# A change to a kernel

A Trainium2 kernel in Tile for eight cores. Each change is traced through the code before it is run; then its result is given, and at the end why.

## The inputs

From the reference program:

~~~python
kernel_name = 'mk_pixart_resid_d1_seqx_r2_bda9a6'
~~~

The reference program's inputs, by name, type and shape, before any split over the cores:

~~~text
x: bfloat16 [4, 1024, 512]
cond_1024: bfloat16 [4, 512]
ctx_1024: bfloat16 [4, 1024, 512]
L0_xcond_q_mu: bfloat16 [1, 1, 512]
L0_xcond_q_logsig: bfloat16 [1, 1, 512]
L0_xcond_lnkv_g: bfloat16 [512]
L0_xcond_lnkv_b: bfloat16 [512]
L0_xcond_lnq_g: bfloat16 [512]
L0_xcond_lnq_b: bfloat16 [512]
L0_xcond_lnm_g: bfloat16 [512]
L0_xcond_lnm_b: bfloat16 [512]
L0_xcond_lnp_g: bfloat16 [512]
L0_xcond_lnp_b: bfloat16 [512]
L0_xcond_wk: bfloat16 [512, 512]
L0_xcond_bk: bfloat16 [512]
L0_xcond_wv: bfloat16 [512, 512]
L0_xcond_bv: bfloat16 [512]
L0_xcond_wq: bfloat16 [512, 512]
L0_xcond_bq: bfloat16 [512]
L0_xcond_wu: bfloat16 [512, 512]
L0_xcond_bu: bfloat16 [512]
L0_xcond_w1: bfloat16 [512, 512]
L0_xcond_b1: bfloat16 [512]
L0_xcond_w2: bfloat16 [512, 512]
L0_xcond_b2: bfloat16 [512]
L0_ffn_w_router: bfloat16 [512]
L0_ffn_W_qkv: bfloat16 [1536, 512]
L0_ffn_W_out: bfloat16 [512, 512]
L0_ffn_g1: bfloat16 [512]
L0_ffn_g2: bfloat16 [512]
L0_ffn_W1: bfloat16 [1365, 512]
L0_ffn_W2: bfloat16 [1365, 512]
L0_ffn_W3: bfloat16 [512, 1365]
~~~

## The kernel

This version passes the check below. Parts that the changes do not touch are left out, as marked.

~~~python
import numpy as np
import ml_dtypes
from concourse import mybir, bass
from concourse.libnrt import TRN2_NUM_CORES_PER_NODE, PhysicalAddress, get_dma_mask_from_physical, logical_to_physical_core_id
from concourse.kernels.custom_comms.operand import DstId, remote_transfer
F32 = mybir.dt.float32
BF = mybir.dt.bfloat16
F16 = mybir.dt.float16
U32 = mybir.dt.uint32
A = mybir.AluOpType
AF = mybir.ActivationFunctionType
AX = mybir.AxisListType.X
NODE = TRN2_NUM_CORES_PER_NODE
LN_EPS = 1e-5
RMS_EPS = 1e-6
SC = float(np.float32(512.0 ** 0.5))
E_LOG = float(14 * np.log(2.0))
VS = float(2.0 ** 14)
EPS_A = 1e-8
NEG = -30000.0
def input_shard_spec():
    ab = ("core_a", "core_b")
    full = ("core_a", "core_b", "hbm")
    return {
        "x": (ab, "hbm", None),
        "cond_1024": (ab, None),
        "ctx_1024": (ab, None, None),
        "L0_ffn_W_qkv": (full, None),
        "L0_ffn_W_out": (full, None),
        "L0_ffn_W3": (full, None),
    }
def _tables():
    p = np.arange(128)
    cols = []
    tie = []
# ... lines 36 to 39 left out
        for kb in range(4):
# ... lines 41 to 50 left out
        for kb in range(4):
# ... lines 52 to 55 left out
    return np.stack(cols), np.stack(tie)
def p2p(tc, cc, plan, after=None):
    for arm in tc.SwitchCoreId([mybir.EngineType.Pool], n=NODE):
        lg = arm.logical
        r = lg % 8
        taken = 0
        tr = []
        for src, dst, tgt, n, sem in plan(r):
            pd = logical_to_physical_core_id(lg - r + tgt, arm.node_id_4, trn_type="TRN2")
            free = get_dma_mask_from_physical(arm.pa.phys, pd) & ~taken
            mine = [e for e in range(16) if free >> e & 1][:n]
            assert len(mine) == n
            m = sum(1 << e for e in mine)
            taken |= m
            pa = PhysicalAddress.from_phys(pd)
            tr.append(remote_transfer(dst_ids=[DstId(rid=pa.rid, pnc=pa.pnc)], dma_engine_mask=m,
                                      remote_sem=sem.sem, src=src, dst=dst))
        cc.remote_dma_fused(tr)
        if after is not None and r == 0:
            after()
def kernel(tc, ins, outs):
    nc = tc.nc
    out = outs[0]
    V, S, G, PE = nc.vector, nc.scalar, nc.gpsimd, nc.tensor
    X = {k.replace("L0_xcond_", "").replace("L0_ffn_", "f_"): v for k, v in ins.items()}
    groups = [list(range(8))]
    tcols, ttie = _tables()
    tab = nc.inline_tensor(tcols, name="core_cols")
    tabt = nc.inline_tensor(ttie.astype(ml_dtypes.bfloat16), name="core_tie")
    ident = nc.inline_tensor(np.eye(128, dtype=np.float32), name="ident_f32")
    trin = nc.inline_tensor(np.where(np.arange(128)[None, :] <= np.arange(128)[:, None], 0.0, NEG).astype(ml_dtypes.bfloat16), name="tri_bf16")
    zeros = nc.inline_tensor(np.zeros((1, 7 * 2048), ml_dtypes.bfloat16), name="zeros")
    pid = nc.sync.partition_id()
    with tc.sbuf_pool(name="const", bufs=1) as cp, \
# ... lines 90 to 98 left out
        def C(shape, dt, name):
            return cp.tile(shape, dt, name=name)
        def CA(shape, dt, name):
            return ap.tile(shape, dt, name=name)
        def CB(shape, dt, name):
            return bp.tile(shape, dt, name=name)
        def pa(name="pa"):
            return psA.tile([128, 512], F32, name=name, tag="pa")
        def row(n):
            return X[n].rearrange("(o d) -> o d", o=1)
        cur = [C]
        def bc(name, src, pool=None):
            t = (pool or cur[0])([128, 512], BF, "bc_" + name)
            nc.sync.dma_start(out=t[:], in_=src.broadcast_to([128, 512]))
            return t
        cb = CA([128, 8, 512], BF, "cb")
        wkT = ap.tile([128, 4, 512], BF, name="wkT", tag="wkT")
# ... lines 116 to 119 left out
        idf = C([128, 128], F32, "idf")
        tcl = C([128, 280], F32, "tcl")
        rows = CA([32, 128], BF, "rows")
        w1 = CB([128, 4, 512], BF, "w1")
        w2 = CB([128, 4, 512], BF, "w2")
        sq_ = C([128, 4, 192], BF, "sq_")
        so_ = C([128, 4, 64], BF, "so_")
        s1_ = C([128, 4, 160], BF, "s1_")
        s2_ = C([128, 4, 160], BF, "s2_")
        s3_ = C([128, 10, 64], BF, "s3_")
        tlA = wp.tile([85, 2, 512], BF, name="tlA", tag="s2")
# ... lines 131 to 165 left out
        nc.sync.dma_start(out=t3in[:], in_=X["f_W3"][:, 1280:1365])
        nc.sync.dma_start(out=mask[:, 0:128], in_=trin[:, :])
        fidx = C([128, 8], F32, "fidx")
        mhalf = C([128, 8], F32, "mhalf")
        V.memset(mhalf[:], -0.5)
        ones16 = C([128, 2], F16, "ones16")
# ... lines 172 to 174 left out
        onesf = C([128, 128], F32, "onesf")
        V.memset(onesf[:], 1.0)
        id16 = C([128, 128], F16, "id16")
# ... lines 178 to 180 left out
        def pt_tile():
            return psT.tile([128, 2, 4, 128], F16, name="PT", tag="PT")
        def rstd(ve, name):
            rs = sp.tile([128, 1], F32, name="rs" + name, tag="rs")
            G.tensor_tensor(rs[:], ve, mhalf[:, 0:1], op=A.pow)
            return rs
        def bn_ln(src, name):
            st = sp.tile([128, 6], F32, name="st" + name, tag="st")
            V.bn_stats(st[:], src)
            mv = sp.tile([128, 2], F32, name="mv" + name, tag="mv")
            V.bn_aggr(mv[:], st[:])
            ve = sp.tile([128, 1], F32, name="ve" + name, tag="ve")
            V.tensor_scalar(ve[:], mv[:, 1:2], LN_EPS, None, op0=A.add)
            return mv[:, 0:1], rstd(ve[:], name)
        def sq_ln(src, ssum, name, want_var=False):
            nm = sp.tile([128, 2], F32, name="nm" + name, tag="nm")
            V.tensor_scalar(nm[:, 0:1], ssum, -1.0 / 512, None, op0=A.mult)
            ss = sp.tile([128, 1], F32, name="ssq" + name, tag="ssq")
            jk = wp.tile([128, 512], BF, name="jk", tag="jk")
            S.activation(jk[:], src, AF.Square, bias=nm[:, 0:1], accum_out=ss[:])
            ve = sp.tile([128, 1], F32, name="ve" + name, tag="ve")
            V.tensor_scalar(ve[:], ss[:], 1.0 / 512, LN_EPS, op0=A.mult, op1=A.add)
            return nm[:, 0:1], rstd(ve[:], name), ss
        def transpose_to(src16, dst_ap, name, eng):
            PT = pt_tile()
            for c in range(4):
                PE.transpose(PT[:, 0, c, :], src16[:, c * 128:(c + 1) * 128], id16[:])
            if eng == "v":
                V.tensor_copy(dst_ap, PT[:, 0])
            else:
                S.copy(dst_ap, PT[:, 0])
        zT = [CB([128, 4, 256], F16, "zT%d" % g) for g in range(2)]
        slots = [CB([128, 512], F32, "slots%d" % kb) for kb in range(4)]
        def make_z(kb, ssum, eng):
            nm, rs, _ = sq_ln(slots[kb][:], ssum, "z")
            z = wp.tile([128, 512], F16, name="z", tag="z")
            V.tensor_scalar(z[:], slots[kb][:], nm, rs[:], op0=A.add, op1=A.mult)
            g, kl = kb // 2, kb % 2
            transpose_to(z, zT[g][:, :, kl * 128:(kl + 1) * 128], "z", eng)
        warm = sp.tile([128, 1], F32, name="warm", tag="warm")
        S.activation(warm[:], mhalf[:, 0:1], AF.Exp)
        pcol = psD.tile([128, 32], BF, name="pcol", tag="dn")
# ... lines 223 to 231 left out
        N16 = ap.tile([128, 4, 512], F16, name="N16", tag="wkT")
        def fold(dst, lT, r):
            for i in range(4):
                p = pa("fold")
                for c in range(4):
                    PE.matmul(p[:], lhsT=lT[:, c, i * 128:(i + 1) * 128], rhs=r[:, c, :], start=c == 0, stop=c == 3)
                S.copy(dst[:, i, :], p[:])
        xinT = CA([128, 4, 1024], F16, "xinT")
        def ctx_ln(pr):
            xp = psA.tile([128, 4, 2, 128], F16, name="xp", tag="pa")
            for i in range(2):
                nb = 2 * pr + i
                mu, rs = bn_ln(cb[:, nb, :], "c")
                xz = wp.tile([128, 512], F16, name="xz", tag="z1")
# ... lines 246 to 259 left out
        pbk = psD.tile([128, 8], F32, name="pbk", tag="dn")
# ... lines 261 to 265 left out
        KT = CB([128, 4, 1024], F16, "KT")
        Vp = CB([128, 8, 512], F16, "Vp")
        def kproj(q):
            for j in range(4):
                p = pa("pj")
                for c in range(4):
                    PE.matmul(p[:], lhsT=M16[:, c, j * 128:(j + 1) * 128], rhs=xinT[:, c, q * 512:(q + 1) * 512], start=c == 0, stop=c == 3)
                V.tensor_scalar(KT[:, j, q * 512:(q + 1) * 512], p[:], bK[:, j:j + 1], col["lnq_g"][:, j:j + 1], op0=A.add, op1=A.mult)
        els = CA([128, 512], F32, "els")
        S.activation(els[:], q_ls[:], AF.Exp)
        def slot_init(kb):
            mu, rs = bn_ln(xb[:, kb, :], "x")
            t = wp.tile([128, 512], F32, name="t", tag="t")
            V.scalar_tensor_tensor(t[:], xb[:, kb, :], mu, els[:], op0=A.subtract, op1=A.mult)
            ssum = sp.tile([128, 1], F32, name="ssum", tag="ssum")
            V.scalar_tensor_tensor(slots[kb][:], t[:], rs[:], q_mu[:], op0=A.mult, op1=A.add, accum_out=ssum[:])
            make_z(kb, ssum[:], "s")
# ... lines 283 to 289 left out
        SX = [[C([128, 2, 2, 2, 4], F32, "SX%d%d" % (it, q)) for q in range(2)] for it in range(3)]
        scx = C([128, 2, 4], F32, "scx")
        hrcv = C([128, 4, 256], F16, "hrcv")
        rrcv = C([128, 1040], F16, "rrcv")
        dum = C([128, 2], F32, "dum")
        V.memset(dum[:], 0.0)
        E = [CB([128, 8, 256], F16, "E%d" % g) for g in range(2)]
        z1T = [CB([128, 2, 4, 128], F16, "z1T%d" % g) for g in range(4)]
# ... lines 298 to 302 left out
        t3s = C([85, 64], BF, "t3s")
        def pair(cc, src, dst, n, k):
            p2p(tc, cc, lambda r: [(src, dst, r ^ 1, n, cc.sems[k])])
            cc.wait_inc(cc.sems[k], n, acquire=[dst])
        def logits(it, g, pr):
            L = psA.tile([128, 2, 256], F32, name="L", tag="pa")
# ... lines 309 to 315 left out
            nb_ = sp.tile([128, 2], F32, name="nbias", tag="nbias")
# ... lines 317 to 319 left out
        def weights(it, q):
# ... lines 321 to 323 left out
            M = sp.tile([128, 4], F32, name="M", tag="M")
            V.tensor_reduce(M[:], sx[:, :, :, 0, :].rearrange("p a g n -> p n (a g)"), axis=AX, op=A.max)
            d = sp.tile([128, 4, 4], F32, name="d", tag="d")
            V.tensor_tensor(d[:], m_all, M[:].rearrange("p (o n) -> p o n", o=1).broadcast_to([128, 4, 4]), op=A.subtract)
            e = sp.tile([128, 4, 4], F32, name="e", tag="e")
            S.activation(e[:], d[:], AF.Exp, scale=SC)
            if q:
                pre = sp.tile([128, 1], F32, name="pre", tag="pre")
                S.activation(pre[:], e[:, 0, 0:1], AF.Gelu)
            es = sp.tile([128, 4, 4], F32, name="es", tag="es")
            V.scalar_tensor_tensor(es[:], e[:], 1.0 / VS, s_all, op0=A.mult, op1=A.mult)
            ss = sp.tile([128, 4], F32, name="ss", tag="ss")
            V.tensor_reduce(ss[:], es[:].rearrange("p s n -> p n s"), axis=AX, op=A.add)
            rs = sp.tile([128, 4], F32, name="rS", tag="rS")
            V.reciprocal(rs[:], ss[:])
            for g in range(2):
                for i in range(4):
                    nb = 4 * q + i
                    V.tensor_scalar(E[g][:, nb, :], E[g][:, nb, :], e[:, g, i:i + 1], rs[:, i:i + 1], op0=A.mult, op1=A.mult)
        def upd(g, dn):
            us = [pa("u") for _ in range(2)]
            for q in range(2):
# ... lines 346 to 355 left out
        def mlp_in(kb, u, dn):
            dd = sp.tile([128, 1], F32, name="dd", tag="dd")
            V.tensor_scalar(dd[:], dn[:, 2 * kb:2 * kb + 1], 1024 * EPS_A * VS, dn[:, 2 * kb + 1:2 * kb + 2], op0=A.add, op1=A.add)
            rd = sp.tile([128, 1], F32, name="rd", tag="rd")
            V.reciprocal(rd[:], dd[:])
            s1 = bp.tile([128, 512], F32, name="s1", tag="s1_%d" % kb, bufs=1)
            ssum = sp.tile([128, 1], F32, name="ssum", tag="ssum")
            V.scalar_tensor_tensor(s1[:], u[:], rd[:], slots[kb][:], op0=A.mult, op1=A.add, accum_out=ssum[:])
            nm, rs, _ = sq_ln(s1[:], ssum[:], "s1")
            tz = wp.tile([128, 512], F32, name="tz", tag="t")
            V.scalar_tensor_tensor(tz[:], s1[:], nm, gm_r[:], op0=A.add, op1=A.mult)
            z1 = wp.tile([128, 512], F16, name="z1", tag="z1")
            V.tensor_scalar(z1[:], tz[:], rs[:], None, op0=A.mult)
            zl = bp.tile([128, 512], F16, name="zl", tag="zl", bufs=2)
            V.scalar_tensor_tensor(zl[:], tz[:], rs[:], z1[:], op0=A.mult, op1=A.subtract)
            PT = pt_tile()
# ... lines 372 to 379 left out
        def mlp(it, kb, s1):
# ... lines 381 to 388 left out
            gf = bp.tile([128, 512], F32, name="gf", tag="gf", bufs=2)
            S.activation(gf[:], hp[:], AF.Gelu)
            G.tensor_tensor(geT[kb][:, 1, :], gf[:], geT[kb][:, 0, :], op=A.subtract)
            if kb == 3 and it < 2:
                pre = sp.tile([128, 1], F32, name="pre", tag="pre")
# ... lines 394 to 399 left out
            s2 = wp.tile([128, 512], F32, name="s2", tag="s2")
            ssum = sp.tile([128, 1], F32, name="ssum", tag="ssum")
            V.scalar_tensor_tensor(s2[:], wo[:], 1.0, s1[:], op0=A.mult, op1=A.add, accum_out=ssum[:])
            nm, rs, _ = sq_ln(s2[:], ssum[:], "s2")
            t = wp.tile([128, 512], F32, name="t", tag="t")
            V.scalar_tensor_tensor(t[:], s2[:], nm, lg_r[:], op0=A.add, op1=A.mult)
            ssum2 = sp.tile([128, 1], F32, name="ssum2", tag="ssum2")
            V.scalar_tensor_tensor(slots[kb][:], t[:], rs[:], lb_r[:], op0=A.mult, op1=A.add, accum_out=ssum2[:])
            if it < 2:
                make_z(kb, ssum2[:], "s")
        def soft(it, cc, base):
            for pr in range(4):
                logits(it, 0, pr)
            for q in range(2):
                logits(it, 1, 2 * q)
                logits(it, 1, 2 * q + 1)
                pair(cc, SX[it][q][:, 0], SX[it][q][:, 1], 4, base + q)
                weights(it, q)
        def update(it):
            dn = psD.tile([128, 8], F32, name="dn", tag="dn")
            s1 = [None] * 4
            for g in range(2):
                us = upd(g, dn)
                for kl in range(2):
                    s1[2 * g + kl] = mlp_in(2 * g + kl, us[kl], dn)
            for kb in range(4):
                mlp(it, kb, s1[kb])
        with tc.collective(replica_groups=groups, shared_outs=[t[:] for t in SX[0]], sems=2, alternate_barrier_sems=True) as cc:
            soft(0, cc, 0)
        def hilo(dst, src, name):
            h = wp.tile([2, 512], F16, name=name + "_h", tag="z")
            V.tensor_copy(h[:], src)
            l = wp.tile([2, 512], F32, name=name + "_l", tag="s2")
            V.tensor_tensor(l[:], src, h[:], op=A.subtract)
            V.tensor_scalar(l[:], l[:], tcl[0:2, 10:11], None, op0=A.mult)
            V.scalar_tensor_tensor(dst, h[:], tcl[0:2, 9:10], l[:], op0=A.mult, op1=A.add)
# ... lines 436 to 442 left out
        def vproj(nb):
            p = pa("pv")
            for c in range(4):
                PE.matmul(p[:], lhsT=xinT[:, c, nb * 128:(nb + 1) * 128], rhs=N16[:, c, :], start=c == 0, stop=c == 3)
            V.tensor_tensor(Vp[:, nb, :], p[:], bV[:], op=A.add)
        def eps_rows():
            ps2 = pa("ps2")
            for nb in range(8):
                PE.matmul(ps2[0:2, :], lhsT=ones16[:], rhs=Vp[:, nb, :], start=nb == 0, stop=nb == 7)
            ev = wp.tile([2, 512], F32, name="ev", tag="t")
            V.tensor_scalar(ev[:], ps2[0:2, :], VS * EPS_A, None, op0=A.mult)
            hilo(epsV[:], ev[:], "evr")
# ... lines 455 to 462 left out
        b1s = wp.tile([2, 512], F32, name="b1s", tag="t")
# ... lines 464 to 467 left out
        gp = pgm.__enter__()
        qkvT = gp.tile([128, 4, 1536], BF, name="qkvT")
        woT = gp.tile([128, 4, 512], BF, name="woT")
        w1T = gp.tile([128, 4, 1376], BF, name="w1T")
        w2T = gp.tile([128, 4, 1376], BF, name="w2T")
        w3T = gp.tile([128, 11, 512], BF, name="w3T")
        gat = gp.tile([128, 7, 4, 512], BF, name="gat")
        fin = gp.tile([128, 8, 512], BF, name="fin")
        V.tensor_scalar(mask[:, 128:256], onesf[:], tcl[:, 0:1], None, op0=A.mult)
        p12 = psD.tile([128, 8, 88], BF, name="p12", tag="dn")
        for w_ in range(2):
# ... lines 479 to 482 left out
        p3 = psD.tile([128, 64], BF, name="p3", tag="dn")
        PE.transpose(p3[0:85, :], t3in[:], idb[0:64, 0:64])
        V.tensor_copy(t3s[:], p3[0:85, :])
        nc.sync.dma_start(out=gat[:].rearrange("p a b c -> p (a b c)"), in_=zeros[:, :].broadcast_to([128, 7 * 2048]))
        nc.sync.dma_start(out=fin[:].rearrange("p a b -> p (a b)"), in_=zeros[:, 0:4096].broadcast_to([128, 4096]))
        V.tensor_copy(fidx[:], tcl[:, 272:280])
        update(0)
        ffw = [(qkvT[:], sq_[:]), (woT[:], so_[:]), (w3T[:, 0:10, :], s3_[:]), (w1T[:, :, 0:1280], s1_[:]), (w2T[:, :, 0:1280], s2_[:]),
               (w3T[0:85, 10:11, :], t3s[:].rearrange("p (c i) -> p c i", c=1))]
        shared = [t[:] for a in SX[1:] for t in a] + [t[:] for t in (scx, hrcv, rrcv, gat, fin, fidx, dum, qkvT, woT, w1T, w2T, w3T)]
        with tc.collective(replica_groups=groups, shared_outs=shared, sems=10, alternate_barrier_sems=True) as cc:
# ... lines 494 to 496 left out
            for it in range(1, 3):
                soft(it, cc, 2 * it - 2)
                update(it)
            fpm = tc.sbuf_pool(name="ffnq", bufs=1)
            fq = fpm.__enter__()
            pbm.__exit__(None, None, None)
            pcm = tc.sbuf_pool(name="ffnp", bufs=1, side="right")
            fp = pcm.__enter__()
            def C(shape, dt, name):
                return fp.tile(shape, dt, name=name)
            cur[0] = C
            tie = fp.tile([128, 5, 512], BF, name="tie")
            nc.sync.dma_start(out=tie[:], in_=tabt[bass.ds(pid, 1), :, :, :].rearrange("o p k c -> p (o k) c"))
            wr_r = bc("wr", row("f_w_router"))
            g1_r = bc("g1", row("f_g1"))
            g2_r = bc("g2", row("f_g2"))
            hsnd = C([128, 4, 256], F16, "hsnd")
            rsnd = C([128, 1040], F16, "rsnd")
            h16 = C([128, 4, 512], F16, "h16")
            rw16 = C([128, 4, 1024], F16, "rw16")
            bo = C([128, 4, 512], BF, "bo")
            late = []
            for kb in range(4):
                x2 = fq.tile([128, 512], F32, name="x2", tag="x2", bufs=3) if kb else wp.tile([128, 512], F32, name="x2", tag="s2")
                ssum = sp.tile([128, 1], F32, name="ssum", tag="ssum")
                V.scalar_tensor_tensor(x2[:], slots[kb][:], 1.0, xb[:, kb, :], op0=A.mult, op1=A.add, accum_out=ssum[:])
                nm, rs, ss = sq_ln(x2[:], ssum[:], "x2")
                xl = fp.tile([128, 512], F32, name="xl", tag="xl", bufs=4)
                V.tensor_scalar(xl[:], x2[:], nm, rs[:], op0=A.add, op1=A.mult)
                junk = wp.tile([128, 512], F32, name="junk", tag="t")
                V.scalar_tensor_tensor(junk[:], xl[:], 1.0, wr_r[:], op0=A.mult, op1=A.mult, accum_out=scx[:, 0, kb:kb + 1])
                late.append((x2, xl, rs, ss))
            pair(cc, scx[:, 0], scx[:, 1], 4, 4)
            for kb in range(4):
                x2, xl, rs, ss = late[kb]
                r2 = sp.tile([128, 1], F32, name="r2", tag="r2")
                V.tensor_tensor(r2[:], rs[:], rs[:], op=A.mult)
                ms = sp.tile([128, 1], F32, name="ms", tag="ms")
                V.scalar_tensor_tensor(ms[:], ss[:], 1.0 / 512, r2[:], op0=A.mult, op1=A.mult)
                ve = sp.tile([128, 1], F32, name="ve1", tag="ve")
                V.tensor_scalar(ve[:], ms[:], RMS_EPS, None, op0=A.add)
                r1 = rstd(ve[:], "r1")
                V.scalar_tensor_tensor(h16[:, kb, :], xl[:], r1[:], g1_r[:], op0=A.mult, op1=A.mult)
                S.copy(rw16[:, kb, 0:512], xl[:])
            for kb in range(4):
                x2, xl, rs, ss = late[kb]
                base = x2
                G.tensor_tensor(base[:], x2[:], xl[:], op=A.add)
                S.copy(rw16[:, kb, 512:1024], base[:])
                S.copy(bo[:, kb, :], base[:])
            gid = C([128, 4, 2], F16, "gid")
            V.tensor_copy(gid[:], tcl[:, 1:9].rearrange("p (k a) -> p k a", a=2))
            rkh = C([128, 2, 4], F32, "rkh")
            for hh in range(2):
                pr_ = pa("prow")
                for kb in range(4):
                    dg = fp.tile([128, 128], F32, name="dg", tag="dg", bufs=2)
                    V.tensor_scalar(dg[:], idf[:], scx[:, hh, kb:kb + 1], None, op0=A.mult)
                    PE.matmul(pr_[:, kb * 128:(kb + 1) * 128], lhsT=onesf[:], rhs=dg[:], start=True, stop=True)
                for kb in range(4):
                    junk = wp.tile([128, 512], BF, name="junk2", tag="jk")
                    V.scalar_tensor_tensor(junk[:], pr_[:], scx[:, 0, kb:kb + 1], tie[:, 4 if hh else kb, :], op0=A.subtract, op1=A.is_gt, accum_out=rkh[:, hh, kb:kb + 1])
            rk = C([128, 4], F32, "rk")
            V.tensor_tensor(rk[:], rkh[:, 0, :], rkh[:, 1, :], op=A.add)
            P = C([128, 4, 256], F16, "P")
            for kb in range(4):
                V.tensor_scalar(P[:, kb, :], tcl[:, 16:272], rk[:, kb:kb + 1], None, op0=A.is_equal)
            hown = C([128, 4, 256], F16, "hown")
            for c2_ in range(2):
# ... lines 566 to 574 left out
                V.tensor_copy(hown[:, cs, :], v)
            pair(cc, hsnd[:], hrcv[:], 16, 5)
            xown = C([128, 1024], F32, "xown")
            iown = C([128, 2], F32, "iown")
            for oth in (1, 0):
                pi = psD.tile([128, 8], F32, name="pi", tag="dn")
                for kb in range(4):
                    PE.matmul(pi[:, 0:2], lhsT=P[:, kb, oth * 128:(oth + 1) * 128], rhs=gid[:, kb, :], start=kb == 0, stop=kb == 3)
                for hf in range(2):
                    pw = pa("pw")
                    for kb in range(4):
                        PE.matmul(pw[:], lhsT=P[:, kb, oth * 128:(oth + 1) * 128], rhs=rw16[:, kb, hf * 512:(hf + 1) * 512], start=kb == 0, stop=kb == 3)
                    if oth:
                        S.copy(rsnd[:, hf * 512:(hf + 1) * 512], pw[:])
                    else:
                        V.tensor_copy(xown[:, hf * 512:(hf + 1) * 512], pw[:])
                if oth:
                    V.tensor_copy(rsnd[:, 1024:1026], pi[:, 0:2])
                    V.memset(rsnd[:, 1026:1040], 0.0)
                else:
                    V.tensor_copy(iown[:], pi[:, 0:2])
            pair(cc, rsnd[:], rrcv[:], 16, 6)
            cc.wait_inc(cc.sems[9], fsum, acquire=[t[:] for t in (qkvT, woT, w1T, w2T, w3T)])
            p2p(tc, cc, lambda r: [(bo[:], gat[:, r - 1], 0, 8, cc.sems[7])] if r else [(gid[:, 0, :], dum[:].bitcast(F16)[:, 0:2], 0, 8, cc.sems[7])],
                after=lambda: cc.wait_inc(cc.sems[7], 64, acquire=[gat[:], dum[:]]))
            hT = C([128, 4, 256], F16, "hT")
            V.tensor_tensor(hT[:], hown[:], hrcv[:], op=A.add)
            QT = C([128, 4, 128], F16, "QT")
            KT2 = C([128, 4, 256], F16, "KT2")
            V2 = C([128, 2, 512], F16, "V2")
# ... lines 605 to 621 left out
            po = psD.tile([128, 512], F32, name="po", tag="dn")
            mx = C([128, 16], F32, "mx")
            nmx = C([128, 16], F32, "nmx")
            sm = C([128, 16], F32, "sm")
            aT = float(32.0 ** -0.5)
            for hp_ in range(8):
# ... lines 628 to 638 left out
                pe_ = fp.tile([128, 2, 256], F16, name="pexp", tag="pexp", bufs=2)
                for i in range(2):
                    S.activation(pe_[:, i, :], pscs[i][:, 0:256], AF.Exp, bias=nmx[:, h0 + i:h0 + i + 1], scale=aT, accum_out=sm[:, h0 + i:h0 + i + 1])
                PT = pt_tile()
                k = 0
                for i in range(2):
                    for t_ in range(2):
                        PE.transpose(PT[:, k, 2 * i + t_, :], pe_[:, i, t_ * 128:(t_ + 1) * 128], id16[:])
                pT = fp.tile([128, 4, 128], F16, name="pT", tag="pT", bufs=2)
                V.tensor_copy(pT[:], PT[:, k])
# ... lines 649 to 653 left out
            G.tensor_tensor(xs[:, 0:512], xown[:, 0:512], rrcv[:, 0:512], op=A.add)
            G.tensor_tensor(xs[:, 512:1024], xown[:, 512:1024], rrcv[:, 512:1024], op=A.add)
            ia = C([128, 2], F32, "ia")
            V.tensor_tensor(ia[:], iown[:], rrcv[:, 1024:1026], op=A.add)
            gix = C([128, 1], F32, "gix")
            V.scalar_tensor_tensor(gix[:], ia[:, 0:1], 64.0, ia[:, 1:2], op0=A.mult, op1=A.add)
            rsm = C([128, 16], F32, "rsm")
            V.reciprocal(rsm[:], sm[:])
            o16 = fp.tile([128, 512], F16, name="o16", tag="o16")
            V.tensor_tensor(o16[:].rearrange("p (h e) -> p h e", h=16), po[:].rearrange("p (h e) -> p h e", h=16),
                            rsm[:].rearrange("p (h o) -> p h o", o=1).broadcast_to([128, 16, 32]), op=A.mult)
            oT = C([128, 4, 128], F16, "oT")
# ... lines 666 to 669 left out
            y = xs[:, 0:512]
            V.tensor_tensor(y, px[:], xs[:, 0:512], op=A.add)
            ssq = C([128, 1], F32, "ssq")
            jk = wp.tile([128, 512], BF, name="jk", tag="jk")
            S.activation(jk[:], y, AF.Square, accum_out=ssq[:])
            ba = xs[:, 512:1024]
            V.tensor_tensor(ba, px[:], xs[:, 512:1024], op=A.add)
            ve = sp.tile([128, 1], F32, name="ve2", tag="ve")
            V.tensor_scalar(ve[:], ssq[:], 1.0 / 512, RMS_EPS, op0=A.mult, op1=A.add)
            r2 = rstd(ve[:], "rms2")
            h2 = fp.tile([128, 512], F16, name="h2", tag="o16")
            V.scalar_tensor_tensor(h2[:], y, r2[:], g2_r[:], op0=A.mult, op1=A.mult)
            h2T = C([128, 4, 128], F16, "h2T")
            transpose_to(h2, h2T[:], "h2", "v")
            gT = C([128, 11, 128], F16, "gT")
            for fb in range(3):
# ... lines 686 to 693 left out
                for a_, b_, n in segs:
                    sl = slice(a_ * 128, b_ * 128)
                    th = wp.tile([128, 512], F32, name="th", tag="t")
                    S.activation(th[0:n, sl], pu[0:n, sl], AF.Tanh, scale=0.5)
                    t2 = wp.tile([128, 512], F32, name="t2", tag="s2")
                    V.scalar_tensor_tensor(t2[0:n, sl], th[0:n, sl], 1.0, pu[0:n, sl], op0=A.add, op1=A.mult)
                    V.tensor_tensor(gT[0:n, 4 * fb + a_:4 * fb + b_, :].rearrange("p f k -> p (f k)"), t2[0:n, sl], pv[0:n, sl], op=A.mult)
            p3o = pa("p3o")
# ... lines 702 to 704 left out
            fo = wp.tile([128, 512], BF, name="fo", tag="jk")
            V.scalar_tensor_tensor(fo[:], p3o[:], 0.5, ba, op0=A.mult, op1=A.add)
            p2p(tc, cc, lambda r: [(gix[:], fidx[:, r:r + 1], 0, 4, cc.sems[8]), (fo[:], fin[:, r], 0, 4, cc.sems[8])],
                after=lambda: cc.wait_inc(cc.sems[8], 64, acquire=[fin[:], fidx[:]]))
        for r in range(8):
            b, h = r // 2, r % 2
            nc.sync.dma_start(
                out=out[b, h * 512:(h + 1) * 512, :].rearrange("(k p) d -> p k d", p=128), in_=gat[:, r - 1] if r else bo[:])
        fiu = C([128, 8], U32, "fiu")
        V.tensor_copy(fiu[:], fidx[:])
        of = out.rearrange("b n d -> (b n) d")
        for r in range(8):
            G.indirect_dma_start(out=of, out_offset=bass.IndirectOffsetOnAxis(ap=fiu[:, r:r + 1], axis=0), in_=fin[:, r, :], in_offset=None)
        pcm.__exit__(None, None, None)
        fpm.__exit__(None, None, None)
        pgm.__exit__(None, None, None)
~~~

## The check

Each version is built for the chip and then run in the instruction-level simulator with its race detector on. The run must end, and the outputs must be finite and agree with the reference within bounds. A version can fail by a data race, a semaphore race, a deadlock, NaN or inf, wrong values, a read of memory that it has not written, or a refusal by the build. The simulator fills memory that was never written with NaN and refuses most reads of bytes that still belong to an earlier tile. Tile gives a tile its slot at its first write; tiles of one tag take their slots in the order in which the code first writes them, while other ready work may be reordered; a deadlock over slots is found when the kernel is built. The race detector takes semaphore waits and drains, with what follows from them, as order. Queue order serves between TensorE's matmuls and transposes, except in the row-tile case below; on another engine it does not order a compute instruction's write after an earlier compute instruction's read, whatever the distance. It also counts as data races, when nothing orders them, two engines on one PSUM bank and 32-partition quadrant, reads included; two matmuls from different row tiles of one tiling mode into one bank and quadrant; and two Pool instructions in which different Q7 cores both read or both write the same 16 partitions, the cores being counted from each operand's start partition. A wait on an engine's compute instruction covers its earlier compute instructions. Most reads of SBUF or PSUM bytes last written under another tensor's name are refused, padding included.

## Change 1, to the kernel above

~~~diff
--- before.py
+++ after.py
@@ -122,11 +122,11 @@
         rows = CA([32, 128], BF, "rows")
         w1 = CB([128, 4, 512], BF, "w1")
         w2 = CB([128, 4, 512], BF, "w2")
-        sq_ = C([128, 4, 192], BF, "sq_")
-        so_ = C([128, 4, 64], BF, "so_")
-        s1_ = C([128, 4, 160], BF, "s1_")
-        s2_ = C([128, 4, 160], BF, "s2_")
-        s3_ = C([128, 10, 64], BF, "s3_")
+        sq_ = CB([128, 4, 192], BF, "sq_")
+        so_ = CB([128, 4, 64], BF, "so_")
+        s1_ = CB([128, 4, 160], BF, "s1_")
+        s2_ = CB([128, 4, 160], BF, "s2_")
+        s3_ = CB([128, 10, 64], BF, "s3_")
         tlA = wp.tile([85, 2, 512], BF, name="tlA", tag="s2")
         t3in = C([64, 85], BF, "t3in")
         mask = C([128, 256], BF, "mask")
@@ -165,7 +165,6 @@
         nc.sync.dma_start(out=tlA[:, 1, :], in_=X["f_W2"][1280:1365, :])
         nc.sync.dma_start(out=t3in[:], in_=X["f_W3"][:, 1280:1365])
         nc.sync.dma_start(out=mask[:, 0:128], in_=trin[:, :])
-        fidx = C([128, 8], F32, "fidx")
         mhalf = C([128, 8], F32, "mhalf")
         V.memset(mhalf[:], -0.5)
         ones16 = C([128, 2], F16, "ones16")
@@ -290,8 +289,9 @@
         SX = [[C([128, 2, 2, 2, 4], F32, "SX%d%d" % (it, q)) for q in range(2)] for it in range(3)]
         scx = C([128, 2, 4], F32, "scx")
         hrcv = C([128, 4, 256], F16, "hrcv")
-        rrcv = C([128, 1040], F16, "rrcv")
-        dum = C([128, 2], F32, "dum")
+        rrcv = C([128, 512], F16, "rrcv")
+        drcv = C([128, 512], F16, "drcv")
+        dum = C([128, 4], F16, "dum")
         V.memset(dum[:], 0.0)
         E = [CB([128, 8, 256], F16, "E%d" % g) for g in range(2)]
         z1T = [CB([128, 2, 4, 128], F16, "z1T%d" % g) for g in range(4)]
@@ -389,7 +389,7 @@
             gf = bp.tile([128, 512], F32, name="gf", tag="gf", bufs=2)
             S.activation(gf[:], hp[:], AF.Gelu)
             G.tensor_tensor(geT[kb][:, 1, :], gf[:], geT[kb][:, 0, :], op=A.subtract)
-            if kb == 3 and it < 2:
+            if kb == 3:
                 pre = sp.tile([128, 1], F32, name="pre", tag="pre")
                 S.activation(pre[:], gf[:, 0:1], AF.Exp)
             wo = pa("wo")
@@ -472,7 +472,10 @@
         w2T = gp.tile([128, 4, 1376], BF, name="w2T")
         w3T = gp.tile([128, 11, 512], BF, name="w3T")
         gat = gp.tile([128, 7, 4, 512], BF, name="gat")
-        fin = gp.tile([128, 8, 512], BF, name="fin")
+        cur[0] = lambda s_, d_, n_: gp.tile(s_, d_, name=n_)
+        wr_r = bc("wr", row("f_w_router"))
+        g1_r = bc("g1", row("f_g1"))
+        g2_r = bc("g2", row("f_g2"))
         V.tensor_scalar(mask[:, 128:256], onesf[:], tcl[:, 0:1], None, op0=A.mult)
         p12 = psD.tile([128, 8, 88], BF, name="p12", tag="dn")
         for w_ in range(2):
@@ -484,49 +487,58 @@
         PE.transpose(p3[0:85, :], t3in[:], idb[0:64, 0:64])
         V.tensor_copy(t3s[:], p3[0:85, :])
         nc.sync.dma_start(out=gat[:].rearrange("p a b c -> p (a b c)"), in_=zeros[:, :].broadcast_to([128, 7 * 2048]))
-        nc.sync.dma_start(out=fin[:].rearrange("p a b -> p (a b)"), in_=zeros[:, 0:4096].broadcast_to([128, 4096]))
-        V.tensor_copy(fidx[:], tcl[:, 272:280])
         update(0)
         ffw = [(qkvT[:], sq_[:]), (woT[:], so_[:]), (w3T[:, 0:10, :], s3_[:]), (w1T[:, :, 0:1280], s1_[:]), (w2T[:, :, 0:1280], s2_[:]),
                (w3T[0:85, 10:11, :], t3s[:].rearrange("p (c i) -> p c i", c=1))]
-        shared = [t[:] for a in SX[1:] for t in a] + [t[:] for t in (scx, hrcv, rrcv, gat, fin, fidx, dum, qkvT, woT, w1T, w2T, w3T)]
-        with tc.collective(replica_groups=groups, shared_outs=shared, sems=10, alternate_barrier_sems=True) as cc:
+        shared = [t[:] for a in SX[1:] for t in a] + [t[:] for t in (scx, hrcv, rrcv, drcv, gat, dum, qkvT, woT, w1T, w2T, w3T)]
+        with tc.collective(replica_groups=groups, shared_outs=shared, sems=13, alternate_barrier_sems=True) as cc:
             fsum = 0
             for k in (0, 1, 2, 5, 3, 4):
                 fsum += cc.remote_dma_broadcast_einops(ffw[k][0], ffw[k][1], remote_sem=cc.sems[9], repeat="R p c i -> S p c (R i)")
             for it in range(1, 3):
                 soft(it, cc, 2 * it - 2)
                 update(it)
-            fpm = tc.sbuf_pool(name="ffnq", bufs=1)
-            fq = fpm.__enter__()
             pbm.__exit__(None, None, None)
             pcm = tc.sbuf_pool(name="ffnp", bufs=1, side="right")
             fp = pcm.__enter__()
-            def C(shape, dt, name):
+            def F(shape, dt, name):
                 return fp.tile(shape, dt, name=name)
-            cur[0] = C
-            tie = fp.tile([128, 5, 512], BF, name="tie")
+            tie = F([128, 5, 512], BF, "tie")
             nc.sync.dma_start(out=tie[:], in_=tabt[bass.ds(pid, 1), :, :, :].rearrange("o p k c -> p (o k) c"))
-            wr_r = bc("wr", row("f_w_router"))
-            g1_r = bc("g1", row("f_g1"))
-            g2_r = bc("g2", row("f_g2"))
-            hsnd = C([128, 4, 256], F16, "hsnd")
-            rsnd = C([128, 1040], F16, "rsnd")
-            h16 = C([128, 4, 512], F16, "h16")
-            rw16 = C([128, 4, 1024], F16, "rw16")
-            bo = C([128, 4, 512], BF, "bo")
+            ob = F([128, 4, 512], BF, "ob")
+            h16 = F([128, 4, 512], F16, "h16")
+            rw16 = F([128, 4, 512], F16, "rw16")
             late = []
             for kb in range(4):
-                x2 = fq.tile([128, 512], F32, name="x2", tag="x2", bufs=3) if kb else wp.tile([128, 512], F32, name="x2", tag="s2")
+                x2 = gp.tile([128, 512], F32, name="x2_%d" % kb)
                 ssum = sp.tile([128, 1], F32, name="ssum", tag="ssum")
                 V.scalar_tensor_tensor(x2[:], slots[kb][:], 1.0, xb[:, kb, :], op0=A.mult, op1=A.add, accum_out=ssum[:])
                 nm, rs, ss = sq_ln(x2[:], ssum[:], "x2")
-                xl = fp.tile([128, 512], F32, name="xl", tag="xl", bufs=4)
+                xl = F([128, 512], F32, "xl%d" % kb)
                 V.tensor_scalar(xl[:], x2[:], nm, rs[:], op0=A.add, op1=A.mult)
                 junk = wp.tile([128, 512], F32, name="junk", tag="t")
-                V.scalar_tensor_tensor(junk[:], xl[:], 1.0, wr_r[:], op0=A.mult, op1=A.mult, accum_out=scx[:, 0, kb:kb + 1])
+                sci = V.scalar_tensor_tensor(junk[:], xl[:], 1.0, wr_r[:], op0=A.mult, op1=A.mult, accum_out=scx[:, 0, kb:kb + 1])
                 late.append((x2, xl, rs, ss))
             pair(cc, scx[:, 0], scx[:, 1], 4, 4)
+            rkh = F([128, 2, 4], F32, "rkh")
+            P = F([128, 4, 256], F16, "P")
+            def ranks(hh):
+                pr_ = pa("prow")
+                for kb in range(4):
+                    dg = fp.tile([128, 128], F32, name="dg", tag="dg", bufs=4)
+                    V.tensor_scalar(dg[:], idf[:], scx[:, hh, kb:kb + 1], None, op0=A.mult)
+                    PE.matmul(pr_[:, kb * 128:(kb + 1) * 128], lhsT=onesf[:], rhs=dg[:], start=True, stop=True)
+                for kb in range(4):
+                    junk = wp.tile([128, 512], BF, name="junk2", tag="jk")
+                    V.scalar_tensor_tensor(junk[:], pr_[:], scx[:, 0, kb:kb + 1], tie[:, 4 if hh else kb, :], op0=A.subtract, op1=A.is_gt, accum_out=rkh[:, hh, kb:kb + 1])
+            ranks(0)
+            ranks(1)
+            rk = F([128, 4], F32, "rk")
+            V.tensor_tensor(rk[:], rkh[:, 0, :], rkh[:, 1, :], op=A.add)
+            for kb in range(4):
+                V.tensor_scalar(P[:, kb, :], tcl[:, 16:272], rk[:, kb:kb + 1], None, op0=A.is_equal)
+            def after(one, first):
+                tc.add_manual_dep(one.ins, first.ins.name, mybir.DependencyInfo(mybir.DependencyClass.NoSync, mybir.DependencyReason.DATA), reason="scores first")
             for kb in range(4):
                 x2, xl, rs, ss = late[kb]
                 r2 = sp.tile([128, 1], F32, name="r2", tag="r2")
@@ -536,32 +548,15 @@
                 ve = sp.tile([128, 1], F32, name="ve1", tag="ve")
                 V.tensor_scalar(ve[:], ms[:], RMS_EPS, None, op0=A.add)
                 r1 = rstd(ve[:], "r1")
-                V.scalar_tensor_tensor(h16[:, kb, :], xl[:], r1[:], g1_r[:], op0=A.mult, op1=A.mult)
-                S.copy(rw16[:, kb, 0:512], xl[:])
+                xg = F([128, 512], F32, "xg%d" % kb)
+                after(G.tensor_tensor(xg[:], xl[:], g1_r[:], op=A.mult), sci)
+                S.activation(h16[:, kb, :], xg[:], AF.Copy, scale=r1[:])
+                S.copy(rw16[:, kb, :], xl[:])
             for kb in range(4):
                 x2, xl, rs, ss = late[kb]
-                base = x2
-                G.tensor_tensor(base[:], x2[:], xl[:], op=A.add)
-                S.copy(rw16[:, kb, 512:1024], base[:])
-                S.copy(bo[:, kb, :], base[:])
-            gid = C([128, 4, 2], F16, "gid")
-            V.tensor_copy(gid[:], tcl[:, 1:9].rearrange("p (k a) -> p k a", a=2))
-            rkh = C([128, 2, 4], F32, "rkh")
-            for hh in range(2):
-                pr_ = pa("prow")
-                for kb in range(4):
-                    dg = fp.tile([128, 128], F32, name="dg", tag="dg", bufs=2)
-                    V.tensor_scalar(dg[:], idf[:], scx[:, hh, kb:kb + 1], None, op0=A.mult)
-                    PE.matmul(pr_[:, kb * 128:(kb + 1) * 128], lhsT=onesf[:], rhs=dg[:], start=True, stop=True)
-                for kb in range(4):
-                    junk = wp.tile([128, 512], BF, name="junk2", tag="jk")
-                    V.scalar_tensor_tensor(junk[:], pr_[:], scx[:, 0, kb:kb + 1], tie[:, 4 if hh else kb, :], op0=A.subtract, op1=A.is_gt, accum_out=rkh[:, hh, kb:kb + 1])
-            rk = C([128, 4], F32, "rk")
-            V.tensor_tensor(rk[:], rkh[:, 0, :], rkh[:, 1, :], op=A.add)
-            P = C([128, 4, 256], F16, "P")
-            for kb in range(4):
-                V.tensor_scalar(P[:, kb, :], tcl[:, 16:272], rk[:, kb:kb + 1], None, op0=A.is_equal)
-            hown = C([128, 4, 256], F16, "hown")
+                after(G.tensor_tensor(x2[:], x2[:], xl[:], op=A.add), sci)
+            hsnd = F([128, 4, 256], F16, "hsnd")
+            hown = F([128, 4, 256], F16, "hown")
             for c2_ in range(2):
                 ph = pa("ph")
                 for ci in range(2):
@@ -572,36 +567,25 @@
                 cs = slice(2 * c2_, 2 * c2_ + 2)
                 S.copy(hsnd[:, cs, 128:256], v[:, :, 0:128])
                 V.tensor_copy(hsnd[:, cs, 0:128], v[:, :, 128:256])
-                V.tensor_copy(hown[:, cs, :], v)
+                S.copy(hown[:, cs, :], v)
             pair(cc, hsnd[:], hrcv[:], 16, 5)
-            xown = C([128, 1024], F32, "xown")
-            iown = C([128, 2], F32, "iown")
+            rsnd = F([128, 512], F16, "rsnd")
+            xown = F([128, 512], F32, "xown")
             for oth in (1, 0):
-                pi = psD.tile([128, 8], F32, name="pi", tag="dn")
+                pw = pa("pw")
                 for kb in range(4):
-                    PE.matmul(pi[:, 0:2], lhsT=P[:, kb, oth * 128:(oth + 1) * 128], rhs=gid[:, kb, :], start=kb == 0, stop=kb == 3)
-                for hf in range(2):
-                    pw = pa("pw")
-                    for kb in range(4):
-                        PE.matmul(pw[:], lhsT=P[:, kb, oth * 128:(oth + 1) * 128], rhs=rw16[:, kb, hf * 512:(hf + 1) * 512], start=kb == 0, stop=kb == 3)
-                    if oth:
-                        S.copy(rsnd[:, hf * 512:(hf + 1) * 512], pw[:])
-                    else:
-                        V.tensor_copy(xown[:, hf * 512:(hf + 1) * 512], pw[:])
+                    PE.matmul(pw[:], lhsT=P[:, kb, oth * 128:(oth + 1) * 128], rhs=rw16[:, kb, :], start=kb == 0, stop=kb == 3)
                 if oth:
-                    V.tensor_copy(rsnd[:, 1024:1026], pi[:, 0:2])
-                    V.memset(rsnd[:, 1026:1040], 0.0)
+                    S.copy(rsnd[:], pw[:])
                 else:
-                    V.tensor_copy(iown[:], pi[:, 0:2])
+                    S.copy(xown[:], pw[:])
             pair(cc, rsnd[:], rrcv[:], 16, 6)
             cc.wait_inc(cc.sems[9], fsum, acquire=[t[:] for t in (qkvT, woT, w1T, w2T, w3T)])
-            p2p(tc, cc, lambda r: [(bo[:], gat[:, r - 1], 0, 8, cc.sems[7])] if r else [(gid[:, 0, :], dum[:].bitcast(F16)[:, 0:2], 0, 8, cc.sems[7])],
-                after=lambda: cc.wait_inc(cc.sems[7], 64, acquire=[gat[:], dum[:]]))
-            hT = C([128, 4, 256], F16, "hT")
+            hT = F([128, 4, 256], F16, "hT")
             V.tensor_tensor(hT[:], hown[:], hrcv[:], op=A.add)
-            QT = C([128, 4, 128], F16, "QT")
-            KT2 = C([128, 4, 256], F16, "KT2")
-            V2 = C([128, 2, 512], F16, "V2")
+            QT = F([128, 4, 128], F16, "QT")
+            KT2 = F([128, 4, 256], F16, "KT2")
+            V2 = F([128, 2, 512], F16, "V2")
             pq = pa("pq")
             for j in range(4):
                 for c in range(4):
@@ -620,9 +604,9 @@
                     PE.matmul(pv[:], lhsT=hT[:, c, t_ * 128:(t_ + 1) * 128], rhs=qkvT[:, c, 1024:1536], start=c == 0, stop=c == 3)
                 V.tensor_copy(V2[:, t_, :], pv[:])
             po = psD.tile([128, 512], F32, name="po", tag="dn")
-            mx = C([128, 16], F32, "mx")
-            nmx = C([128, 16], F32, "nmx")
-            sm = C([128, 16], F32, "sm")
+            mx = F([128, 16], F32, "mx")
+            nmx = F([128, 16], F32, "nmx")
+            sm = F([128, 16], F32, "sm")
             aT = float(32.0 ** -0.5)
             for hp_ in range(8):
                 j, o = hp_ // 2, (hp_ % 2)
@@ -636,52 +620,46 @@
                     V.tensor_reduce(mx[:, h0 + i:h0 + i + 1], psc[:, 0:256], axis=AX, op=A.max)
                     pscs.append(psc)
                 V.tensor_scalar(nmx[:, h0:h0 + 2], mx[:, h0:h0 + 2], -aT, None, op0=A.mult)
-                pe_ = fp.tile([128, 2, 256], F16, name="pexp", tag="pexp", bufs=2)
+                pe_ = fp.tile([128, 2, 256], F16, name="pexp", tag="pexp", bufs=3)
                 for i in range(2):
                     S.activation(pe_[:, i, :], pscs[i][:, 0:256], AF.Exp, bias=nmx[:, h0 + i:h0 + i + 1], scale=aT, accum_out=sm[:, h0 + i:h0 + i + 1])
                 PT = pt_tile()
-                k = 0
                 for i in range(2):
                     for t_ in range(2):
-                        PE.transpose(PT[:, k, 2 * i + t_, :], pe_[:, i, t_ * 128:(t_ + 1) * 128], id16[:])
+                        PE.transpose(PT[:, 0, 2 * i + t_, :], pe_[:, i, t_ * 128:(t_ + 1) * 128], id16[:])
                 pT = fp.tile([128, 4, 128], F16, name="pT", tag="pT", bufs=2)
-                V.tensor_copy(pT[:], PT[:, k])
+                V.tensor_copy(pT[:], PT[:, 0])
                 for i in range(2):
                     h = h0 + i
                     for t_ in range(2):
                         PE.matmul(po[:, 32 * h:32 * h + 32], lhsT=pT[:, 2 * i + t_, :], rhs=V2[:, t_, 32 * h:32 * h + 32], start=t_ == 0, stop=t_ == 1)
             xs = xown
-            G.tensor_tensor(xs[:, 0:512], xown[:, 0:512], rrcv[:, 0:512], op=A.add)
-            G.tensor_tensor(xs[:, 512:1024], xown[:, 512:1024], rrcv[:, 512:1024], op=A.add)
-            ia = C([128, 2], F32, "ia")
-            V.tensor_tensor(ia[:], iown[:], rrcv[:, 1024:1026], op=A.add)
-            gix = C([128, 1], F32, "gix")
-            V.scalar_tensor_tensor(gix[:], ia[:, 0:1], 64.0, ia[:, 1:2], op0=A.mult, op1=A.add)
-            rsm = C([128, 16], F32, "rsm")
+            G.tensor_tensor(xs[:], xown[:], rrcv[:], op=A.add)
+            rsm = F([128, 16], F32, "rsm")
             V.reciprocal(rsm[:], sm[:])
             o16 = fp.tile([128, 512], F16, name="o16", tag="o16")
             V.tensor_tensor(o16[:].rearrange("p (h e) -> p h e", h=16), po[:].rearrange("p (h e) -> p h e", h=16),
                             rsm[:].rearrange("p (h o) -> p h o", o=1).broadcast_to([128, 16, 32]), op=A.mult)
-            oT = C([128, 4, 128], F16, "oT")
+            oT = F([128, 4, 128], F16, "oT")
             transpose_to(o16, oT[:], "o", "v")
             px = pa("px")
             for c in range(4):
                 PE.matmul(px[:], lhsT=oT[:, c, :], rhs=woT[:, c, :], start=c == 0, stop=c == 3)
-            y = xs[:, 0:512]
-            V.tensor_tensor(y, px[:], xs[:, 0:512], op=A.add)
-            ssq = C([128, 1], F32, "ssq")
+            y = F([128, 512], F32, "y")
+            V.tensor_tensor(y[:], px[:], xs[:], op=A.add)
+            ssq = F([128, 1], F32, "ssq")
             jk = wp.tile([128, 512], BF, name="jk", tag="jk")
-            S.activation(jk[:], y, AF.Square, accum_out=ssq[:])
-            ba = xs[:, 512:1024]
-            V.tensor_tensor(ba, px[:], xs[:, 512:1024], op=A.add)
+            S.activation(jk[:], y[:], AF.Square, accum_out=ssq[:])
+            xa = F([128, 512], F32, "xa")
+            S.copy(xa[:], px[:])
             ve = sp.tile([128, 1], F32, name="ve2", tag="ve")
             V.tensor_scalar(ve[:], ssq[:], 1.0 / 512, RMS_EPS, op0=A.mult, op1=A.add)
             r2 = rstd(ve[:], "rms2")
             h2 = fp.tile([128, 512], F16, name="h2", tag="o16")
-            V.scalar_tensor_tensor(h2[:], y, r2[:], g2_r[:], op0=A.mult, op1=A.mult)
-            h2T = C([128, 4, 128], F16, "h2T")
+            V.scalar_tensor_tensor(h2[:], y[:], r2[:], g2_r[:], op0=A.mult, op1=A.mult)
+            h2T = F([128, 4, 128], F16, "h2T")
             transpose_to(h2, h2T[:], "h2", "v")
-            gT = C([128, 11, 128], F16, "gT")
+            gT = F([128, 11, 128], F16, "gT")
             for fb in range(3):
                 fs = list(range(4 * fb, min(4 * fb + 4, 11)))
                 pu, pv = pa("pu"), pa("pvv")
@@ -698,23 +676,30 @@
                     t2 = wp.tile([128, 512], F32, name="t2", tag="s2")
                     V.scalar_tensor_tensor(t2[0:n, sl], th[0:n, sl], 1.0, pu[0:n, sl], op0=A.add, op1=A.mult)
                     V.tensor_tensor(gT[0:n, 4 * fb + a_:4 * fb + b_, :].rearrange("p f k -> p (f k)"), t2[0:n, sl], pv[0:n, sl], op=A.mult)
+            PTs = F([128, 2, 4, 128], F16, "PTs")
+            PT = pt_tile()
+            for blk in range(2):
+                for kb in range(4):
+                    PE.transpose(PT[:, blk, kb, :], P[:, kb, blk * 128:(blk + 1) * 128], id16[:])
+                S.copy(PTs[:, blk], PT[:, blk])
             p3o = pa("p3o")
             for f in range(11):
                 n = min(128, 1365 - f * 128)
                 PE.matmul(p3o[:], lhsT=gT[0:n, f, :], rhs=w3T[0:n, f, :], start=f == 0, stop=f == 10)
-            fo = wp.tile([128, 512], BF, name="fo", tag="jk")
-            V.scalar_tensor_tensor(fo[:], p3o[:], 0.5, ba, op0=A.mult, op1=A.add)
-            p2p(tc, cc, lambda r: [(gix[:], fidx[:, r:r + 1], 0, 4, cc.sems[8]), (fo[:], fin[:, r], 0, 4, cc.sems[8])],
-                after=lambda: cc.wait_inc(cc.sems[8], 64, acquire=[fin[:], fidx[:]]))
-        for r in range(8):
-            b, h = r // 2, r % 2
-            nc.sync.dma_start(
-                out=out[b, h * 512:(h + 1) * 512, :].rearrange("(k p) d -> p k d", p=128), in_=gat[:, r - 1] if r else bo[:])
-        fiu = C([128, 8], U32, "fiu")
-        V.tensor_copy(fiu[:], fidx[:])
-        of = out.rearrange("b n d -> (b n) d")
-        for r in range(8):
-            G.indirect_dma_start(out=of, out_offset=bass.IndirectOffsetOnAxis(ap=fiu[:, r:r + 1], axis=0), in_=fin[:, r, :], in_offset=None)
+            dl = F([128, 512], F16, "dl")
+            V.scalar_tensor_tensor(dl[:], p3o[:], 0.5, xa[:], op0=A.mult, op1=A.add)
+            pair(cc, dl[:], drcv[:], 16, 7)
+            for kb in range(4):
+                pf = pa("pf")
+                PE.matmul(pf[:], lhsT=PTs[:, 0, kb, :], rhs=dl[:], start=True, stop=False)
+                PE.matmul(pf[:], lhsT=PTs[:, 1, kb, :], rhs=drcv[:], start=False, stop=True)
+                V.tensor_tensor(ob[:, kb, :], pf[:], late[kb][0][:], op=A.add)
+                sem = cc.sems[(8, 10, 11, 12)[kb]]
+                p2p(tc, cc, lambda r: [(ob[:, kb], gat[:, r - 1, kb], 0, 8, sem)] if r else [(ones16[:, 0:1], dum[:, kb:kb + 1], 0, 8, sem)],
+                    after=lambda: cc.wait_inc(sem, 64, acquire=[gat[:, :, kb], dum[:, kb:kb + 1]]))
+        ov = out.rearrange("b (h k p) d -> p (b h) k d", h=2, k=4, p=128)
+        for kb in range(4):
+            nc.sync.dma_start(out=ov[:, 0, kb, :], in_=ob[:, kb])
+            nc.sync.dma_start(out=ov[:, 1:8, kb, :], in_=gat[:, :, kb, :])
         pcm.__exit__(None, None, None)
-        fpm.__exit__(None, None, None)
         pgm.__exit__(None, None, None)
~~~

### Trace

1. The diff, in order.
   - `sq_` to `s3_` move from the const pool to the `CB` pool.
   - `fidx` and `fin` go. `rrcv` shrinks to [128,512], `drcv` is new, `dum` becomes F16 [128,4].
   - The Exp warm-up in `mlp` now runs also at `it == 2`.
   - `wr_r`, `g1_r`, `g2_r` and four `x2_%d` move into `gp`; the `ffnq` pool goes.
   - The collective has 13 semaphores.
   - `ranks` moves ahead of the norm loop; `xg` on Pool feeds an ACT Copy with scale `r1`; manual edges go to `sci`.
   - `rw16` halves; `gid`, `iown`, `gix` go; `hown` and `xown` are copied by ScalarE.
   - The `bo` gather is removed. `y` and `xa` get own tiles; `pexp` has 3 bufs.
   - `PTs`, `dl`, pair 7 and four `pf` scatter matmuls are added, then four sends into `gat`.
   - The output is written by eight DMAs, with no indirect DMA.

2. Semaphores. `soft` for it=1 uses base 0 (sems 0, 1), for it=2 base 2 (sems 2, 3). Then 4 (scores), 5 (`hsnd`), 6 (`rsnd`), 7 (`dl`), 9 (weights), and `(8, 10, 11, 12)[kb]`. The highest index is 12 of 13, and no index serves two purposes. Each pair send adds its n and the wait asks for that n: 16 for pair 7. For the final sends, seven cores add 8 each, 56, and core 0 sends itself 8 more: 64, which the wait asks for. A count cannot be met by another kb's sends, as each kb has its own semaphore.

3. Does late binding of `sem` and `kb` in the lambdas pick a wrong value? `p2p` calls `plan(r)` and `after()` before it returns, inside the same trip, so kb is current. The local `def after(one, first)` does not touch the keyword of `p2p`.

4. Can core 0's waits hang? Core 0's Pool waits on sem 8 before it sends kb=1. Core 1 needs core 0's `dl`, whose send stands before those waits. Cores 1 to 7 have no wait in the final four sends. No cycle follows.

5. The values. Old routed rows were `0.5*p3o + px + base`; now `dl = 0.5*p3o + px`, and base is added in `ob = pf + x2`, x2 having been overwritten by x2 + xl. `P[row, slot]` block 0 is the own half (`oth` 0 goes to `xown`), block 1 goes to the partner. `PTs[:,0,kb,:]` is [slot,row], so `lhsT.T @ dl` puts slot rows back on token rows. The partner's `dl` holds the slots this core sent it as block 1, so `drcv` with `PTs[:,1]` matches. A row with rank at or above 256 has an all-zero P row and takes exactly x2. `rw16` keeps xl, so `xs` is the old first half.

6. Output map. `b (h k p) d -> p (b h) k d`: b steps 1024 rows, h 512, so (b h) is one stride of 512 rows and index r = 2b+h. The old code used b=r//2, h=r%2. For kb=0, core r's rows land at 512r+p, for kb=3 at 512r+384+p. `ov[:,1:8,kb,:]` is [128,7,512], as is `gat[:,:,kb,:]`.

7. PSUM. `PT` is 2*4*128*2 = 2048 bytes, one bank. Eight transposes write it while `S.copy(PTs[:, blk], PT[:, blk])` reads half; Tile serializes two engines on one bank of a tensor. `pf` is a start/stop pair in its own tile, so no other group clears its bits. ScalarE and VectorE both read `px` and `ph`; the same tracking separates them. For `pf`, operands are F16 on both sides and F32 in PSUM.

8. First writes. `ones16` is already used as lhsT in `eps_rows`; its fill is on a left-out line. `dum` is memset, `gat` is zeroed before the collective, `drcv` is acquired by pair 7 before PE reads it. `PTs`, `dl`, `xa`, `y` are written whole. `wr_r` and `g1_r` are loaded into `gp` before use, and `gp` outlives `fp`.

9. Space, per partition. Const: -1536-512-3*1280 = -5888, and the `CB` pool +5888, so their joint peak is unchanged. `gp`: -8192 for `fin`, +3072 for rows, +8192 for x2, so +3072, while `ffnq` (6144) disappears. In `fp` the differing tiles sum to about 20512 before and 27648 after, +7136. In the late phase 7136+3072-6144-5888 = -1824, a little smaller.

10. Slots over the pool change. `slots[kb]` is read after `pbm.__exit__`, and `fp` may overlay it, so xl0 may wait for the read of `slots[3]` by x2_3. x2_3 must then not need xl0. The four x2 now have distinct names in `gp`, hence four slots (helpers with `bufs=1` show that the name is the tag). `wr_r` no longer lies in `fp` either. That cycle does not form; the sp counts are not printed.

11. `sq_` to `s3_` are sources of `remote_dma_broadcast_einops` and now lie in memory which `fp` tiles can take. Can tie or xl overwrite a source still being sent? The broadcasts are issued before it=1; `cc.wait_inc(cc.sems[9], ...)` comes after the first `fp` writes and covers arrivals, not own sends. What orders this is Tile's release of a tile, which depends on all its accessors, the broadcast among them. The printed lines do not show how a remote send reports that its source has been read. This remains the one open place, with two `soft`/`update` rounds in between.

12. The manual edges are NoSync from a Pool instruction to the last `sci` on VectorE: scheduling order only. The true data (xl, x2) are tracked by Tile; `sci` needs nothing from xg, so no cycle. The in-place Pool add on x2 keeps one access pattern.

13. `S.activation(h16, xg, AF.Copy, scale=r1[:])`: the Trainium skill states that scale may be a [128,1] pointer operand and that Copy gets its own operand handling, without a ban. xl*g1*r1 equals the old product. The extra `pre` at it=2 reads `gf` just written.

14. Weighing: counts, values, shapes and space close. The riskiest new access is the overlay of the broadcast sources by `fp`; the line that closes it is Tile's release on all accessors of the `CB` tiles. If that failed, a race would be met first; a refused Copy operand is less likely. The forecast is that the version passes.

Verdict before the run: it passes the check (chance of passing: 66 in 100).

### Result

The version passed the check.

## Why change 1 passed

A near version was refused by the build:

~~~text
ValueError: Not enough space for pool "gatp" with 96.5 kb per partition, max_allocated=0 in MemoryType.SB. There was 92.09375 kb per partition left
Pool allocated at kernel.py:520
~~~

From that version to this one:

~~~diff
--- before.py
+++ after.py
@@ -473,11 +473,8 @@
         w3T = gp.tile([128, 11, 512], BF, name="w3T")
         gat = gp.tile([128, 7, 4, 512], BF, name="gat")
-        tie = gp.tile([128, 5, 512], BF, name="tie")
-        ob = gp.tile([128, 4, 512], BF, name="ob")
         cur[0] = lambda s_, d_, n_: gp.tile(s_, d_, name=n_)
         wr_r = bc("wr", row("f_w_router"))
         g1_r = bc("g1", row("f_g1"))
         g2_r = bc("g2", row("f_g2"))
-        nc.sync.dma_start(out=tie[:], in_=tabt[bass.ds(pid, 1), :, :, :].rearrange("o p k c -> p (o k) c"))
         V.tensor_scalar(mask[:, 128:256], onesf[:], tcl[:, 0:1], None, op0=A.mult)
         p12 = psD.tile([128, 8, 88], BF, name="p12", tag="dn")
@@ -507,4 +504,7 @@
             def F(shape, dt, name):
                 return fp.tile(shape, dt, name=name)
+            tie = F([128, 5, 512], BF, "tie")
+            nc.sync.dma_start(out=tie[:], in_=tabt[bass.ds(pid, 1), :, :, :].rearrange("o p k c -> p (o k) c"))
+            ob = F([128, 4, 512], BF, "ob")
             h16 = F([128, 4, 512], F16, "h16")
             rw16 = F([128, 4, 512], F16, "rw16")
~~~

Space is where the version could most easily have broken. The `gp` tiles of the passing version add up, in bytes per partition, as `qkvT` 12288, `woT` 4096, `w1T` and `w2T` 11008 each, `w3T` 11264, `gat` 28672, three `bc` rows 3072 and four `x2_%d` 8192: 89600, or 87.5 KiB.

The near version also had `tie` (5120) and `ob` (4096) there. That gives 98816 bytes, exactly the message's 96.5 kb, against 92.09375 kb left. It missed by 4.40625 KiB; this version fits with 4.59375 KiB to spare, taking the message's space as unchanged.

The pool "gatp" opens while the `CB` pool is still live, since `pbm.__exit__(None, None, None)` comes only after the last `update(it)`. The lines that keep it right are `tie = F([128, 5, 512], BF, "tie")` with its DMA, and `ob = F(...)`. They put 9 KiB into `fp`, opened after that exit. `tie` is still filled before `ranks` reads it, and `ob` is written only after `pf`. The rule, from the message, is that a pool must fit whole in what is left where it is placed.

The message's 96.5 also needs four separate `x2` slots, so the names do keep them apart.

The trace in hindsight. The forecast was right. Step 9 touched the deciding resource, but by differences and never as `gp`'s total against space.
- Step 1: "four `pf` scatter matmuls": four tiles, eight matmuls.
- Step 4: "Core 0's Pool waits on sem 8": `cc.wait_inc` by default executes nothing and holds no engine; later accesses to acquired buffers wait. No hang stands.
- Step 9: "Const: -1536-512-3*1280 = -5888" omits `fidx` -32, `rrcv` -1056, `drcv` +1024: -5952. "about 20512 before" omits `gid`, `iown`, `ia`, `gix`, `fiu`, which take 160 bytes, each padded to 32: 20672, so +6976 and -2048 late.

Step 10's tag rule was inferred from the helpers, and the near message confirms it. Step 11's overlay ran clean in the simulator; the chip is not run. Steps 8 and 10 leaned partly on left-out lines.

To carry over. When tiles move between pools, add up in bytes each pool that grows and compare it with the space left at the point where it opens, counting the pools still live there. A smaller late phase says nothing about that earlier point.
